# A change to a kernel

A Trainium2 kernel in raw Bass. Each change is traced through the code before it is run; then its result is given, and at the end why.

## The inputs

From the reference program:

~~~python
kernel_name = 'mk_gnn_preln_d1_gnn_r8_8262ed'
_drawn_inputs = setup_inputs
def setup_inputs(seed: int=0):
    np.random.seed(seed)
    _w = jnp.asarray
    def _rec_inputs():
        import jax
        import jax.numpy as jnp
        _gk = jax.random.key(seed)
        x = -0.0002117 + 1 * jax.random.normal(jax.random.fold_in(_gk, 1), (6250, 512), jnp.float32)
        src = jax.random.randint(jax.random.fold_in(_gk, 2), (100000,), 0, 6250, jnp.int32)
        dst = jax.random.randint(jax.random.fold_in(_gk, 3), (100000,), 0, 6250, jnp.int32)
        _o = jnp.argsort(dst, stable=True)
        src = src[_o]
        dst = dst[_o]
        return (x, src, dst)
    x, src, dst = _rec_inputs()
    def _L0_gnn_setup():
        import jax, jax.numpy as jnp
        import numpy as np
        N = 6250
        E = 20000
        D = 512
        H = 512
        NEG_SLOPE = 0.01
        def _cheb_norm(src, dst, n):
            deg = jax.ops.segment_sum(jnp.ones((src.shape[0],), jnp.float32), src, num_segments=n)
            dinv = jnp.where(deg > 0, jax.lax.rsqrt(jnp.maximum(deg, 1.0)), 0.0)
            return -dinv[src] * dinv[dst]
        def _cheb_conv(x, src, dst, norm, W0, W1, b):
            def prop(h):
                return jax.ops.segment_sum(h[src] * norm[:, None], dst, num_segments=x.shape[0])
            out = x @ W0
            tx1 = prop(x)
            out = out + tx1 @ W1
            return out + b
        def _layer_norm(x, gamma, beta, eps=1e-05):
            mu = jnp.mean(x, axis=-1, keepdims=True)
            var = jnp.mean(jnp.square(x - mu), axis=-1, keepdims=True)
            return (x - mu) * jax.lax.rsqrt(var + eps) * gamma + beta
        key = jax.random.key(seed)
        ks = jax.random.split(key, 8)
        s_in = 1.0 / np.sqrt(D)
        s_h = 1.0 / np.sqrt(H)
        x = jax.random.normal(ks[0], (N, D), jnp.float32)
        edge_index = jax.random.randint(ks[1], (2, E), 0, N, dtype=jnp.int64)
        return {'x': x, 'W1_0': jax.random.normal(ks[2], (D, H), jnp.float32) * s_in, 'W1_1': jax.random.normal(ks[3], (D, H), jnp.float32) * s_in, 'b1': jnp.zeros((H,), jnp.float32), 'gamma': jnp.ones((H,), jnp.float32), 'beta': jnp.zeros((H,), jnp.float32), 'W2_0': jax.random.normal(ks[4], (H, H), jnp.float32) * s_h, 'W2_1': jax.random.normal(ks[5], (H, H), jnp.float32) * s_h, 'b2': jnp.zeros((H,), jnp.float32), 'edge_index': edge_index}
    _L0_gnn_all = _L0_gnn_setup()
    _L0_gnn_in = {k: v for k, v in _L0_gnn_all.items() if k in ('W1_0', 'W1_1', 'b1', 'gamma', 'beta', 'W2_0', 'W2_1', 'b2')}
    del _L0_gnn_all
    return {'x': x, 'src': src, 'dst': dst, 'L0_gnn_W1_0': _L0_gnn_in['W1_0'], 'L0_gnn_W1_1': _L0_gnn_in['W1_1'], 'L0_gnn_b1': _L0_gnn_in['b1'], 'L0_gnn_gamma': _L0_gnn_in['gamma'], 'L0_gnn_beta': _L0_gnn_in['beta'], 'L0_gnn_W2_0': _L0_gnn_in['W2_0'], 'L0_gnn_W2_1': _L0_gnn_in['W2_1'], 'L0_gnn_b2': _L0_gnn_in['b2']}
def setup_inputs(seed=0):
    import zlib
    import numpy as np
    out = dict(_drawn_inputs(seed))
    spreads = {'L0_gnn_b1': (0.0, 0.1),
     'L0_gnn_gamma': (1.0, 0.2),
     'L0_gnn_beta': (0.0, 0.1),
     'L0_gnn_b2': (0.0, 0.1)}
    factors = {}
    for name, (base, spread) in spreads.items():
        noise = np.random.default_rng([zlib.crc32(name.encode()), seed]).standard_normal(out[name].shape)
        drawn = base * np.exp(spread * noise) if base else spread * noise
        out[name] = jnp.asarray(drawn.astype(out[name].dtype))
    for name, factor in factors.items():
        out[name] = (out[name] * factor).astype(out[name].dtype)
    return out
~~~

## The kernel

This version passes the check below. Parts that the changes do not touch are left out, as marked.

~~~python
from contextlib import ExitStack
import concourse.bass as bass
from concourse import mybir
F32 = mybir.dt.float32
F32R = mybir.dt.float32r
I32 = mybir.dt.int32
U32 = mybir.dt.uint32
BF16 = mybir.dt.bfloat16
ALU = mybir.AluOpType
ACT = mybir.ActivationFunctionType
AX_X = mybir.AxisListType.X
P = 128
EPS = 1e-5
SLOPE = 0.01
class Count:
    def __init__(self, sem, base=0):
        self.sem, self.base, self.n = sem, base, 0
    def add(self, instruction):
        instruction.then_inc(self.sem, 1)
        self.n += 1
    def settle(self, engine):
        engine.wait_ge(self.sem, self.base + self.n)
def gnn_kernel(nc, x, src, dst, W10, W11, b1, gamma, beta, W20, W21, b2, out):
    N, D = x.shape
    E = src.shape[0]
    KC = D // P
    TR = 125
    NT = N // TR
    XH = 5
    NH = NT // XH
    GJ = 10
    NG = NT // GJ
    TA = 112
    EP = 125
    EC = E // EP
    HC = EC // NT
    SLOTS = 15
    CAP = SLOTS * P
    STRIDE = 1892
    NC = 53
    LAST = 110
    BASE_MAX = N - P
    STATIC = 120
    SPLIT = (0, 1, 2, 3, 6, 7, 9, 10, 14)
    NS = len(SPLIT)
    NBUF = 9
    NB = 3
    GW = 5
    TILE_SHIFT = 22
    TILE_MUL = -(-2**TILE_SHIFT // NT)
    assert NT * TR == N and NT == GJ * NG and NT == XH * NH and GJ % XH == 0 and EP * EC == E and HC * NT == EC
    assert HC % 2 == 0 and NT % 2 == 0 and NC % 2 == 1 and NS % NB == 0 and SLOTS % GW == 0
    assert (NC - 2) * STRIDE + CAP < E and (NC - 1) * STRIDE + CAP >= E and STATIC * (NC - 2) + P >= N - LAST
    for node in range(N):
        exact = node * TILE_MUL
        for near in (exact * (1 - 2.0**-23), exact * (1 + 2.0**-23)):
            assert int(near) >> TILE_SHIFT == node // NT and near < 2**31
    table = [nc.dram_tensor(f"table{n}", [N, D], F32, kind="Internal").ap() for n in range(2)]
    node_scales = nc.dram_tensor("node_scales", [N, 4], F32, kind="Internal").ap()
    ctx = ExitStack()
    with ctx:
        def sb(name, shape, dt=F32):
            return ctx.enter_context(nc.sbuf_tensor(name, shape, dt))
        def sem(name):
            return ctx.enter_context(nc.semaphore(name))
        arena = sb("arena", [P, NT * D])
        nodes = arena[0:TR, :].rearrange("p (t n) -> p t n", n=D)
        def room(first, count):
            return arena[:, first * D:(first + count) * D].rearrange("p (c n) -> p c n", n=D)
        rows = [room(u * SLOTS, SLOTS) for u in range(2)]
        weights_2 = [room(2 * SLOTS + k * KC, KC) for k in range(2)]
# ... lines 72 to 75 left out
        stage, txs, txT = [room(at_own + 4 + n, 1)[:, 0, :] for n in range(3)]
        gen_rows = room(at_own + 7, 1)[0:EP, 0, :]
        assert at_own + 8 <= NT
        high = [sb(f"high{a}", [P, D], F32R)[:, :] for a in range(NBUF)]
        low = [sb(f"low{a}", [P, D], F32R)[:, :] for a in range(NBUF)]
# ... lines 81 to 91 left out
        loc_now = sb("loc_now", [P, 2, SLOTS])
        src_i = sb("src_i", [EP, EC], I32)
        dst_f = sb("dst_f", [EP, EC])
        work = sb("work", [P, XH + 2, D])
        node_vec = sb("node_vec", [TR, 12, NT])
        scal_all = sb("scal_all", [TR, NT, 4])
        scal = sb("scal", [P, NC * 4])
# ... lines 99 to 105 left out
        nxt_i = sb("nxt_i", [EP, 1], I32)
# ... lines 107 to 112 left out
        base_i = sb("base_i", [1, NC], I32)
# ... lines 114 to 121 left out
        room_d = weights_1[1][:, :, :].rearrange("p a b -> p (a b)")
        rhot = room_c[0:EP, 0:TR * HC].bitcast(BF16).rearrange("p (u g n c) -> p u g n c", u=2, n=TR, c=2)
        qhot = room_d[0:EP, 0:NT * HC].bitcast(BF16).rearrange("p (u g n c) -> p u g n c", u=2, n=NT, c=2)
        r_b = room_d[0:EP, NT * HC:NT * HC + EC // 2].bitcast(BF16)
        q_b = room_d[0:EP, NT * HC + EC // 2:NT * HC + EC].bitcast(BF16)
        iota_n = room_d[0:EP, NT * HC + EC:NT * HC + EC + TR].bitcast(BF16).rearrange("p (n c) -> p n c", c=2)
        junk = work[0:TR, 0:XH, :].rearrange("p a b -> p (a b)").bitcast(BF16).rearrange("p (j n) -> p j n", n=D)
        scratch = work[0:EP, XH:XH + 2, :].rearrange("p a b -> p (a b)")
        tmp1 = scratch[:, 0:EC].bitcast(I32)
        sortcmp = scratch[:, 0:EC]
        dst_i = dst_f[:, :].bitcast(I32)
        dst_slots = loc_all[:, :].bitcast(I32)
        ps = [ctx.enter_context(nc.psum_tensor(f"ps{n}", [P, 512], F32)) for n in range(8)]
        tx_ps, tr_ps, mm_ps, high_ps = [ps[0], ps[1]], ps[2], [ps[3], ps[4]], [ps[5], ps[6], ps[7]]
        hist_ps, misc_ps = ps[5], ps[6]
        s_src, s_dst, s_nxt, s_edges = sem("src_in"), sem("dst_in"), sem("nxt_in"), sem("chunk_edges_in")
        s_w = [sem(f"w{L}_in") for L in range(2)]
        s_vec = sem("bias_gamma_beta_in")
        s_iota = sem("iota_done")
        s_const = sem("constants_done")
        s_setup = sem("setup_steps")
        s_x = [sem(f"x_in{h}") for h in range(NH)]
        s_sums, s_mean, s_ssq = sem("row_sums_ready"), sem("mean_ready"), sem("row_squares_ready")
# ... lines 145 to 148 left out
        s_deg1, s_sqdeg = sem("deg_ready"), sem("sqrt_deg_ready")
        s_scales, s_scal_out = sem("node_scales_ready"), sem("node_scales_out")
        s_norm, s_ha, s_hd = sem("norm_ready"), sem("scalar_h_ready"), sem("vector_h_ready")
        s_viol, s_violsum = sem("viol_ready"), sem("viol_in_psum")
        s_base, s_basesum, s_flag = sem("base_ready"), sem("base_in_psum"), sem("flag_ready")
        s_idx, s_dsts = sem("edge_src_in"), sem("edge_dst_in")
        s_loc = sem("loc_ready")
        s_tab = sem("table0_out")
        s_gath = [[sem(f"slot_rows_in{u}_{c}") for c in range(SLOTS)] for u in range(2)]
        s_pass, s_dpass, s_apass = sem("pool_passed"), sem("vector_passed"), sem("scalar_passed")
        s_idxc = sem("idx_copied")
        s_locc = sem("loc_copied")
        s_hot = sem("hot_ready")
        s_slot = sem("slot_summed")
        s_tx = sem("tx_in_psum")
        s_txs = sem("txs_ready")
        s_t1, s_txT = sem("txT_in_psum"), sem("txT_ready")
        s_own = [sem(f"own_rows_in{u}") for u in range(2)]
        s_scal = sem("scales_in")
        s_t2, s_ownT = sem("ownT_in_psum"), sem("ownT_ready")
        s_do, s_d1 = sem("own_dense_done"), sem("dense_in_psum")
        s_epi = sem("epilogue_steps")
        s_evar, s_estd = sem("epi_var_ready"), sem("epi_std_ready")
        s_hips, s_high, s_low = sem("high_in_psum"), sem("high_ready"), sem("low_ready")
        s_h1 = sem("h1_ready")
        s_slope, s_hs1 = sem("sloped_ready"), sem("hs1_ready")
        s_tab1 = sem("table1_out")
        s_xr = [sem(f"residual_in{u}") for u in range(2)]
        s_res = sem("residual_added")
        s_fin = sem("out_ready")
        s_out = sem("out_out")
# ... lines 180 to 184 left out
        def col(a, t):
            return a[:, bass.ds(t, 1)]
        def split_no(L, i, c):
            return (L * NC + i) * NS + SPLIT.index(c)
        def last_use(L, i, a):
            if a >= NBUF:
                return (L * NC + i + 2) * SLOTS + SPLIT[a - NBUF] + 1
            before = max(b for b in range(NS) if b % NBUF == a)
            return (L * NC + i + 1) * SLOTS + SPLIT[before] + 1
        def scale(i, n):
            return scal[:, bass.ds(i * 4 + n, 1)]
        def use_no(L, u, h):
            return L * ((NC + 1) // 2 if u == 0 else NC // 2) + h
        def hot_of(u, c):
            return hots[:, (u * SLOTS + c) * P:(u * SLOTS + c + 1) * P]
        K_EPI = 5
        def chunks_of(engine, step):
            step(0, 0, 0)
            step(1, 1, 0)
            with engine.Fori(0, NC // 2 - 2) as k:
                step(2 * k + 2, 0, k + 1)
                step(2 * k + 3, 1, k + 1)
            for i in range(NC - 3, NC):
                step(i, i % 2, i // 2)
        def at_least(i, n):
            return not isinstance(i, int) or i >= n
        def at_most(i, n):
            return not isinstance(i, int) or i <= n
        @block.sync
        def _(sp):
            x_rows = x.rearrange("(p t) n -> p t n", t=NT)
            table_rows = table[0].rearrange("(p t) n -> p t n", t=NT)
            parts = ((0, TA), (TA, TR))
            sp.dma_start(src_i[:, :], src.rearrange("(p c) -> p c", p=EP)).then_inc(s_src, 16)
            for h in range(NH):
                for n0, n1 in parts:
                    sp.dma_start(nodes[n0:n1, h * XH:(h + 1) * XH, :],
                                 x_rows[n0:n1, h * XH:(h + 1) * XH, :]).then_inc(s_x[h], 16)
            def edge_slots(array, target, s):
                sp.dma_start(target[:, 0:(NC - 1) * SLOTS].rearrange("p (k c) -> p k c", c=SLOTS),
                             bass.AP(array.tensor, 0, [[SLOTS, P], [STRIDE, NC - 1], [1, SLOTS]])).then_inc(s, 16)
                sp.dma_start(target[:, (NC - 1) * SLOTS:NC * SLOTS],
                             array[E - CAP:E].rearrange("(p c) -> p c", c=SLOTS)).then_inc(s, 16)
            edge_slots(dst, dst_slots, s_dsts)
            edge_slots(src, idx_all, s_idx)
            sp.wait_ge(s_scales, 1)
            sp.dma_start(node_scales.rearrange("(p t) c -> p (t c)", t=NT),
                         scal_all[:, :, :].rearrange("p t c -> p (t c)")).then_inc(s_scal_out, 16)
            for h in range(NH):
                sp.wait_ge(s_ha, 3 * (h + 1))
                sp.wait_ge(s_hd, 2 * (h + 1))
                for n0, n1 in parts:
                    sp.dma_start(table_rows[n0:n1, h * XH:(h + 1) * XH, :],
                                 nodes[n0:n1, h * XH:(h + 1) * XH, :]).then_inc(s_tab, 16)
            for k, w in enumerate((W10, W11)):
                sp.dma_start(weights[0][k][:, :, :], w.rearrange("(k p) n -> p k n", p=P)).then_inc(s_w[0], 16)
            def first_node(i):
                return sp.value_load(base_i[0:1, bass.ds(i, 1)], min_val=0, max_val=BASE_MAX)
            def load_own(L, i, u):
                sp.dma_start(own[u], table[L][bass.ds(first_node(i), P), :]).then_inc(s_own[u], 16)
            def load_residual(i, u):
                sp.dma_start(xin[u], x[bass.ds(first_node(i), P), :]).then_inc(s_xr[u], 16)
            def store_chunk(array, i, s):
                if isinstance(i, int) and i == NC - 1:
                    sp.dma_start(array[N - LAST:N, :], stage[P - LAST:P, :]).then_inc(s, 16)
                else:
                    sp.dma_start(array[bass.ds(first_node(i), P), :], stage).then_inc(s, 16)
            sp.wait_ge(s_base, 1)
            sp.wait_ge(s_tab, 2 * 16 * NH)
            for L in range(2):
                if L == 1:
                    sp.wait_ge(s_tab1, 16 * (NC + 1))
                load_own(L, 0, 0)
                load_own(L, 1, 1)
                if L == 0:
                    for target, array in ((bias1, b1), (gam, gamma), (bet, beta), (bias2, b2)):
                        sp.dma_start(target, array.partition_broadcast(P)).then_inc(s_vec, 16)
                else:
                    load_residual(0, 0)
                    load_residual(1, 1)
                sp.wait_ge(s_t2, L * NC + 1)
                load_own(L, 2, 0)
                sp.wait_ge(s_t2, L * NC + 2)
                load_own(L, 3, 1)
                if L == 0:
                    for k, w in enumerate((W20, W21)):
                        sp.dma_start(weights[1][k], w.rearrange("(k p) n -> p k n", p=P)).then_inc(s_w[1], 16)
                array, s, s_ready = (out, s_out, s_fin) if L else (table[1], s_tab1, s_hs1)
                def done(i, u):
                    if at_most(i, NC - 5):
                        sp.wait_ge(s_t2, L * NC + i + 3)
                        load_own(L, i + 4, u)
                    sp.wait_ge(s_ready, i + 3)
                    store_chunk(array, i, s)
                    if L == 1 and at_most(i, NC - 3):
                        load_residual(i + 2, u)
                with sp.Fori(0, NC // 2 - 2) as k:
                    done(2 * k, 0)
                    done(2 * k + 1, 1)
                for i in range(NC - 5, NC):
                    done(i, i % 2)
            sp.wait_ge(s_out, 16 * (NC + 1))
        @block.gpsimd
        def _(pool):
            nc.gpsimd.iota(iota_i[:, :], pattern=[[1, P]], base=0, channel_multiplier=0).then_inc(s_iota, 1)
            nc.gpsimd.iota(part_i[:, :], pattern=[[1, 1]], base=0, channel_multiplier=1).then_inc(s_iota, 1)
            bad = {}
            def gather_chunk(L, i, u):
                n = L * NC + i
                pool.wait_ge(s_idxc, n + 1)
                for c in range(SLOTS):
                    if c % GW == 0:
                        pool.wait_ge(s_slot, n * SLOTS + c + GW)
                        pool.sem_inc(s_pass, 1)
                    nc.gpsimd.indirect_dma_start(
                        out=rows[u][:, c, :], out_offset=None, in_=table[L][:, :],
                        in_offset=bass.IndirectOffsetOnAxis(ap=idx_now[:, u, c:c + 1].bitcast(U32), axis=0),
                    ).then_inc(s_gath[u][c], 16)
                with pool.If(bad["pool"] > 0):
                    with pool.Fori(0, EC) as e:
                        m = n * EC + e
                        pool.wait_ge(s_gmm, m + 1)
                        nc.gpsimd.tensor_copy(gen_idx[:, :], src_i[:, bass.ds(e, 1)]).then_inc(s_gidx, 1)
                        pool.wait_ge(s_gidx, m + 1)
                        pool.sem_inc(s_pass, 1)
                        nc.gpsimd.indirect_dma_start(
                            out=gen_rows, out_offset=None, in_=table[L][:, :],
                            in_offset=bass.IndirectOffsetOnAxis(ap=gen_idx[:, 0:1].bitcast(U32), axis=0),
                        ).then_inc(s_ggath, 16)
                    pool.wait_ge(s_gmm, (n + 1) * EC + 1)
                    pool.sem_inc(s_pass, 1)
                    nc.gpsimd.inc_swdge_sem([s_ggath], [16 * EC], mode="sub")
                    pool.sem_inc(s_greset, 1)
            pool.wait_ge(s_base, 1)
            pool.wait_ge(s_scal_out, 16)
            with pool.Fori(0, NC) as i:
                first = pool.value_load(base_i[0:1, bass.ds(i, 1)], min_val=0, max_val=BASE_MAX)
                pool.dma_start(scal[:, bass.ds(i * 4, 4)],
                               node_scales[bass.ds(first, P), :]).then_inc(s_scal, 16)
            pool.wait_ge(s_flag, 1)
            bad["pool"] = pool.value_load(flag_i[0:1, 0:1], min_val=0, max_val=1)
            pool.wait_ge(s_tab, 2 * 16 * NH)
            for L in range(2):
                if L == 1:
                    pool.wait_ge(s_tab1, 16 * (NC + 1))
                with pool.Fori(0, NC // 2) as k:
                    gather_chunk(L, 2 * k, 0)
                    gather_chunk(L, 2 * k + 1, 1)
                gather_chunk(L, NC - 1, 0)
        @block.scalar
        def _(act):
            act.dma_start(dst_i, dst.rearrange("(p c) -> p c", p=EP)).then_inc(s_dst, 16)
            act.wait_ge(s_setup, 1)
            with nc.allow_non_contiguous_dma(reason="single edges of the edge list"):
                act.dma_start(nxt_i[0:EP - 1, :],
                              dst[EC:E].rearrange("(p c) -> p c", c=EC)[:, 0:1]).then_inc(s_nxt, 16)
                act.dma_start(edge_i[0:1, 0, 0:NC - 2],
                              dst[0:(NC - 2) * STRIDE].rearrange("(k c) -> c k", c=STRIDE)[STRIDE - 1:STRIDE, :]
                              ).then_inc(s_edges, 16)
                act.dma_start(edge_i[0:1, 0, NC - 2:NC - 1],
                              dst[E - CAP - 1:E - CAP].rearrange("(k c) -> k c", c=1)).then_inc(s_edges, 16)
                act.dma_start(edge_i[0:1, 1, 0:NC - 2],
                              dst[CAP:CAP + (NC - 2) * STRIDE].rearrange("(k c) -> c k", c=STRIDE)[0:1, :]
                              ).then_inc(s_edges, 16)
                act.dma_start(edge_i[0:1, 1, NC - 2:NC - 1],
                              dst[CAP + (NC - 2) * STRIDE:CAP + (NC - 2) * STRIDE + 1].rearrange("(k c) -> k c", c=1)
                              ).then_inc(s_edges, 16)
            def row_sums(g):
                for j in range(GJ):
                    t = g * GJ + j
                    if j % XH == 0:
                        act.wait_ge(s_x[t // XH], 32)
                    last = nc.scalar.activation(nodes[:, t, :], nodes[:, t, :], ACT.Copy, accum_out=col(row_sum, t))
                last.then_inc(s_sums, 1)
            def row_squares(g):
                act.wait_ge(s_mean, g + 1)
                if g:
                    act.wait_ge(s_ssq, g)
                for j in range(GJ):
                    t = g * GJ + j
                    last = nc.scalar.activation(junk[:, j, :], nodes[:, t, :], ACT.Square, bias=col(nmean, t),
                                                accum_out=col(row_ssq, t))
                last.then_inc(s_ssq, 1)
            def take_stds(g):
                act.wait_ge(s_var, g + 1)
                nc.scalar.activation(row_std[:, g * GJ:(g + 1) * GJ], row_veps[:, g * GJ:(g + 1) * GJ],
                                     ACT.Sqrt).then_inc(s_std, 1)
# ... lines 372 to 374 left out
                    row_sums(g + 1)
                row_squares(g)
                if g >= 1:
                    take_stds(g - 1)
            take_stds(NG - 1)
            act.wait_ge(s_deg1, 1)
            nc.scalar.activation(sqdeg, deg1, ACT.Sqrt).then_inc(s_sqdeg, 1)
            act.wait_ge(s_norm, 1)
            for h in range(NH):
                for t in range(h * XH, h * XH + 3):
                    nc.scalar.activation(nodes[:, t, :], nodes[:, t, :], ACT.Relu, bias=col(bias_all, t),
                                         scale=col(scale_all, t)).then_inc(s_ha, 1)
            def copy_idx(L, i, u):
                nc.scalar.copy(idx_now[:, u, :], idx_all[:, bass.ds(i * SLOTS, SLOTS)]).then_inc(s_idxc, 1)
            def make_high(L, i, u, h, which):
                for c in which:
                    a = SPLIT.index(c)
                    s = split_no(L, i, c)
                    act.wait_ge(s_gath[u][c], 16 * (use_no(L, u, h) + 1))
                    if not isinstance(s, int) or s >= NB:
                        act.wait_ge(s_low, s - NB + 1)
                    nc.scalar.copy(high_ps[a % NB][:, :].bitcast(F32R), rows[u][:, c, :]).then_inc(s_hips, 1)
                    act.wait_ge(s_slot, last_use(L, i, a))
                    nc.scalar.copy(high[a % NBUF], rows[u][:, c, :]).then_inc(s_high, 1)
            def take_tx(L, i, u):
                n = L * NC + i
                act.wait_ge(s_tx, n + 1)
                act.wait_ge(s_t1, n + 1)
                act.sem_inc(s_apass, 1)
                nc.scalar.activation(txs, tx_ps[u][:, :], ACT.Copy, scale=scale(i, 0)).then_inc(s_txs, 1)
            def copy_txT(L, i):
                n = L * NC + i
                act.wait_ge(s_t1, n + 2)
                act.wait_ge(s_d1, n + 1)
                nc.scalar.copy(txT, tr_ps[:, :]).then_inc(s_txT, 1)
            def copy_own(L, i, u):
                n = L * NC + i
                act.wait_ge(s_t2, n + 1)
                if L == 1 and not at_least(i, 1):
                    act.wait_ge(s_do, n + 1)
                elif at_least(i, 2) or L == 1:
                    act.wait_ge(s_do, n)
                nc.scalar.copy(ownT[u], tr_ps[:, :]).then_inc(s_ownT, 1)
            def take_std(i):
                act.wait_ge(s_evar, i + 1)
                nc.scalar.activation(std[:, 0:1], veps[:, 0:1], ACT.Sqrt).then_inc(s_estd, 1)
            def make_sloped(i, u):
                act.wait_ge(s_h1, i + 1)
                if at_least(i, 1):
                    act.wait_ge(s_hs1, i + 2)
                act.sem_inc(s_apass, 1)
                nc.scalar.activation(sloped, mm_ps[u][:, :], ACT.Copy, scale=scale(i, 3)).then_inc(s_slope, 1)
            def layer(L):
                def act_step(i, u, h):
                    def highs(a0, a1):
                        make_high(L, i, u, h, SPLIT[a0:a1])
                    highs(0, 2)
                    copy_own(L, i, u)
                    if L == 0 and at_least(i, 2):
                        take_std(i - 2)
                    highs(2, 4)
                    if L == 0 and at_least(i, 2):
                        make_sloped(i - 2, u)
                    highs(4, 6)
                    if at_least(i, 1):
                        if L == 0 and isinstance(i, int) and i == 1:
                            act.wait_ge(s_scal, 16 * NC)
                        take_tx(L, i - 1, 1 - u)
                    highs(6, 8)
                    if at_least(i, 1):
                        copy_txT(L, i - 1)
                    highs(8, NS)
                    if at_most(i, NC - 3):
                        for c in range(SLOTS):
                            if c not in SPLIT:
                                act.wait_ge(s_gath[u][c], 16 * (use_no(L, u, h) + 1))
                        copy_idx(L, i + 2, u)
                copy_idx(L, 0, 0)
                copy_idx(L, 1, 1)
# ... lines 454 to 470 left out
        def _(dve):
            setup = Count(s_setup)
            dve.sem_inc(s_hist, 2)
            dve.sem_inc(s_slot, 2 * SLOTS)
# ... lines 475 to 482 left out
            dve.sem_inc(s_out, 16)
            setup.add(nc.vector.memset(nxt_i[:, :], N))
            setup.add(nc.vector.memset(ones[:, :], 1.0))
            setup.add(nc.vector.memset(ones_row[:, :], 1.0))
            setup.add(nc.vector.memset(zeros_b[:, :], 0.0))
            setup.add(nc.vector.memset(scal_all[:, :, :], 0.0))
            setup.add(nc.vector.memset(chunk_f[:, :, :], 0.0))
            dve.wait_ge(s_iota, 2)
            setup.add(nc.vector.tensor_copy(iota_f[:, :], iota_i[:, :]))
            setup.add(nc.vector.tensor_copy(part_f[:, :], part_i[:, :]))
            setup.settle(dve)
            nc.vector.tensor_scalar(ident[:, :], iota_f[:, :], part_f[:, 0:1], None,
                                    ALU.is_equal).then_inc(s_const, 1)
            def edge_ids():
                dve.wait_ge(s_src, 16)
                setup.add(nc.vector.tensor_scalar(tmp1, src_i[:, :], float(TILE_MUL), None, ALU.mult))
                setup.settle(dve)
                setup.add(nc.vector.tensor_single_scalar(tmp1, tmp1, TILE_SHIFT, ALU.logical_shift_right))
                setup.settle(dve)
                setup.add(nc.vector.tensor_copy(r_b, tmp1))
                setup.add(nc.vector.scalar_tensor_tensor(out=q_b, in0=tmp1, scalar=-float(NT), in1=src_i[:, :],
                                                         op0=ALU.mult, op1=ALU.add))
                setup.add(nc.vector.tensor_copy(iota_n, iota_f[0:EP, 0:TR].unsqueeze(2).to_broadcast([EP, TR, 2])))
                setup.settle(dve)
            def order():
                dve.wait_ge(s_dst, 16)
                setup.add(nc.vector.tensor_copy(dst_f[:, :], dst_i))
                dve.wait_ge(s_nxt, 16)
                setup.add(nc.vector.tensor_copy(viol[:, 1:2], nxt_i[:, :]))
                setup.settle(dve)
                setup.add(nc.vector.tensor_tensor(sortcmp[:, 0:EC - 1], dst_f[:, 0:EC - 1], dst_f[:, 1:EC],
                                                  ALU.is_gt))
                setup.add(nc.vector.tensor_tensor(sortcmp[:, EC - 1:EC], dst_f[:, EC - 1:EC], viol[:, 1:2],
                                                  ALU.is_gt))
                setup.settle(dve)
                nc.vector.reduce_max(viol[:, 0:1], sortcmp, AX_X).then_inc(s_viol, 1)
            def bases():
                K = NC - 1
                begin, end, after = chunk_f[:, 0, :], chunk_f[:, 1, 0:K], chunk_f[:, 2, 0:K]
                width, clipped, fixed = chunk_f[:, 3, 0:K], chunk_f[:, 4, :], chunk_f[:, 5, :]
                dve.wait_ge(s_edges, 64)
                setup.add(nc.vector.tensor_copy(begin[:, 1:NC], edge_i[:, 0, :]))
                setup.add(nc.vector.tensor_copy(after, edge_i[:, 1, :]))
                setup.settle(dve)
                setup.add(nc.vector.tensor_scalar(begin[:, 1:NC], begin[:, 1:NC], 1.0, None, ALU.add))
                setup.settle(dve)
                setup.add(nc.vector.tensor_copy(end[:, 0:K - 1], begin[:, 1:K]))
                setup.add(nc.vector.memset(end[:, K - 1:K], float(N - LAST)))
                setup.settle(dve)
                setup.add(nc.vector.tensor_tensor(width, end, begin[:, 0:K], ALU.subtract))
                setup.add(nc.vector.tensor_tensor(flags[:, K:2 * K], end, after, ALU.is_gt))
                setup.add(nc.vector.tensor_scalar(flags[:, 2 * K:3 * K], begin[:, 0:K], float(BASE_MAX), None,
                                                  ALU.is_gt))
                setup.add(nc.vector.tensor_scalar(flags[:, 3 * K:3 * K + 1], begin[:, K:NC], float(N - LAST), None,
                                                  ALU.is_gt))
                setup.add(nc.vector.tensor_scalar_min(clipped[:, 0:K], begin[:, 0:K], float(BASE_MAX)))
                setup.add(nc.vector.memset(clipped[:, K:NC], float(BASE_MAX)))
                setup.add(nc.vector.tensor_scalar(fixed, iota_f[0:1, 0:NC], float(STATIC), float(BASE_MAX), ALU.mult,
                                                  ALU.min))
                setup.settle(dve)
                setup.add(nc.vector.tensor_scalar(flags[:, 0:K], width, float(P), None, ALU.is_gt))
                dve.wait_ge(s_violsum, 1)
                setup.add(nc.vector.tensor_copy(flags[:, 3 * K + 1:3 * K + 2], misc_ps[0:1, 128:129]))
                setup.add(nc.vector.tensor_tensor(fixed, fixed, clipped, ALU.subtract))
                setup.settle(dve)
                setup.add(nc.vector.reduce_max(flag_f[:, 0:1], flags[:, :], AX_X))
                setup.settle(dve)
                setup.add(nc.vector.tensor_scalar(flag_f[:, 1:2], flag_f[:, 0:1], 0.0, None, ALU.is_gt))
                setup.settle(dve)
                nc.vector.tensor_copy(flag_i[:, :], flag_f[:, 1:2]).then_inc(s_flag, 1)
                setup.add(nc.vector.scalar_tensor_tensor(out=begin, in0=fixed, scalar=flag_f[:, 1:2], in1=clipped,
                                                         op0=ALU.mult, op1=ALU.add))
                setup.settle(dve)
                nc.vector.tensor_copy(base_i[:, :], begin).then_inc(s_base, 1)
            def hist_hots(t, u):
                columns = bass.ds(t * HC, HC)
                dve.wait_ge(s_hist, t + 1)
                for to, n, ids in ((rhot, TR, r_b), (qhot, NT, q_b)):
                    nc.vector.tensor_tensor(
                        to[:, u], iota_n[:, 0:n, :].unsqueeze(1).to_broadcast([EP, HC // 2, n, 2]),
                        ids[:, columns].rearrange("p (g c) -> p g c", c=2).unsqueeze(2).to_broadcast(
                            [EP, HC // 2, n, 2]), ALU.is_equal).then_inc(s_hhot, 1)
            def of_group(a, g):
                return a[:, g * GJ:(g + 1) * GJ]
            def group_mean(g):
                dve.wait_ge(s_sums, g + 1)
                nc.vector.tensor_scalar(of_group(nmean, g), of_group(row_sum, g), -1.0 / D, None,
                                        ALU.mult).then_inc(s_mean, 1)
            def group_var(g):
                dve.wait_ge(s_ssq, g + 1)
                nc.vector.tensor_scalar(of_group(row_veps, g), of_group(row_ssq, g), 1.0 / D, EPS, ALU.mult,
                                        ALU.add).then_inc(s_var, 1)
            def group_rstd(g):
                dve.wait_ge(s_std, g + 1)
                nc.vector.reciprocal(of_group(rstd, g), of_group(row_std, g)).then_inc(s_rstd, 1)
            edge_ids()
            MEAN_AT, VAR_AT, RSTD_AT = (12, 20, 28, 36, 44), (20, 28, 36, 44, 48), (28, 36, 44, 48, 50)
            for t in range(NT):
                hist_hots(t, t % 2)
                if t == 34:
                    order()
                if t == 39:
                    bases()
                for g in range(NG):
                    if MEAN_AT[g] == t:
                        group_mean(g)
                    if VAR_AT[g] == t:
                        group_var(g)
                    if RSTD_AT[g] == t:
                        group_rstd(g)
            group_rstd(NG - 1)
            post = Count(s_post)
            dve.wait_ge(s_histend, 1)
            nc.vector.tensor_scalar_max(deg1, hist_ps[0:TR, 0:NT], 1.0).then_inc(s_deg1, 1)
            post.add(nc.vector.tensor_scalar(hasdeg, hist_ps[0:TR, 0:NT], 0.0, None, ALU.is_gt))
            dve.wait_ge(s_sqdeg, 1)
            post.add(nc.vector.reciprocal(dinv, sqdeg))
# ... lines 600 to 628 left out
            dve.wait_ge(s_flag, 1)
            bad = dve.value_load(flag_i[0:1, 0:1], min_val=0, max_val=1)
            def copy_loc(L, i, u):
                n = L * NC + i
                if isinstance(i, int) and i == 0:
                    dve.wait_ge(s_slot, (L * NC + 2) * SLOTS)
                else:
                    dve.wait_ge(s_slot, (n + 1) * SLOTS)
                nc.vector.tensor_copy(loc_now[:, u, :], loc_all[:, bass.ds(i * SLOTS, SLOTS)]).then_inc(s_locc, 1)
                dve.wait_ge(s_locc, n + 1)
            def hots_of(u, first, end):
                for c in range(first, end):
                    nc.vector.tensor_scalar(hot_of(u, c), iota_f[:, :], loc_now[:, u, c:c + 1], None,
                                            ALU.is_equal).then_inc(s_hot, 1)
            def make_low(L, i, u, c):
                a = SPLIT.index(c)
                dve.wait_ge(s_hips, split_no(L, i, c) + 1)
                dve.wait_ge(s_slot, last_use(L, i, a))
                nc.vector.tensor_tensor(low[a % NBUF], rows[u][:, c, :], high_ps[a % NB][:, :],
                                        ALU.subtract).then_inc(s_low, 1)
            def general(L, i):
                n = L * NC + i
                with dve.If(bad > 0):
                    with dve.Fori(0, EC) as e:
                        m = n * EC + e
                        dve.wait_ge(s_gmm, m + 1)
                        nc.vector.tensor_tensor(gen_loc[:, :], dst_f[:, bass.ds(e, 1)],
                                                base_f[0:EP, bass.ds(i, 1)], ALU.subtract).then_inc(s_gloc, 1)
                        dve.wait_ge(s_gloc, m + 1)
                        nc.vector.tensor_scalar(gen_hot[:, :], iota_f[0:EP, :], gen_loc[:, 0:1], None,
                                                ALU.is_equal).then_inc(s_ghot, 1)
# ... lines 660 to 675 left out
            def norm1(i, u, epi):
                dve.wait_ge(s_estd, i + 1)
                epi.add(nc.vector.reciprocal(veps[:, 1:2], std[:, 0:1]))
                epi.settle(dve)
                nc.vector.scalar_tensor_tensor(out=mm_ps[u][:, :], in0=mm_ps[u][:, :], scalar=veps[:, 1:2],
                                               in1=bet, op0=ALU.mult, op1=ALU.add).then_inc(s_h1, 1)
                assert epi.n == K_EPI
            def finish1(i, u):
                dve.wait_ge(s_slope, i + 1)
                dve.wait_ge(s_tab1, 16 * (i + 1))
                dve.sem_inc(s_dpass, 1)
                nc.vector.scalar_tensor_tensor(out=stage, in0=mm_ps[u][:, :], scalar=scale(i, 2), in1=sloped,
                                               op0=ALU.mult, op1=ALU.max).then_inc(s_hs1, 1)
            def finish2(i, u, h):
                dve.wait_ge(s_d1, NC + i + 2)
                dve.wait_ge(s_xr[u], 16 * (h + 1))
                dve.sem_inc(s_dpass, 1)
                nc.vector.scalar_tensor_tensor(out=mm_ps[u][:, :], in0=mm_ps[u][:, :], scalar=scale(i, 1),
                                               in1=xin[u], op0=ALU.mult, op1=ALU.add).then_inc(s_res, 1)
                dve.wait_ge(s_res, i + 1)
                dve.wait_ge(s_out, 16 * (i + 1))
                nc.vector.tensor_tensor(stage, mm_ps[u][:, :], bias2, ALU.add).then_inc(s_fin, 1)
# ... lines 698 to 700 left out
                    def lows(a0, a1):
                        for c in SPLIT[a0:a1]:
                            make_low(L, i, u, c)
                    def next_hots(c0, c1):
                        if more:
                            hots_of(1 - u, c0, c1)
# ... lines 707 to 748 left out
        def _(pe):
            def transposes(to, source):
                for k in range(KC):
                    last = nc.tensor.transpose(to[:, k * P:(k + 1) * P], source[:, k * P:(k + 1) * P], ident[:, :])
                return last
            def dense(to, source, w, start, stop):
                for k in range(KC):
                    last = nc.tensor.matmul(to[:, :], source[:, k * P:(k + 1) * P], w[:, k, :],
                                            start=start and k == 0, stop=stop and k == KC - 1)
                return last
            def histogram(t, u):
                pe.wait_ge(s_hhot, 2 * t + 2)
                for c in range(HC):
                    last = nc.tensor.matmul(hist_ps[0:TR, 0:NT], rhot[:, u, c // 2, :, c % 2],
                                            qhot[:, u, c // 2, :, c % 2], start=False, stop=False)
                last.then_inc(s_hist, 1)
            pe.wait_ge(s_const, 1)
            nc.tensor.matmul(hist_ps[:, 0:NT], zeros_b[:, 0:P], zeros_b[:, 0:NT], start=True, stop=False)
            for t in range(36):
                histogram(t, t % 2)
            pe.wait_ge(s_viol, 1)
            nc.tensor.matmul(misc_ps[0:1, 128:129], viol[:, 0:1], ones[0:EP, 0:1], start=True,
                             stop=True).then_inc(s_violsum, 1)
            for t in range(36, 42):
                histogram(t, t % 2)
            pe.wait_ge(s_base, 1)
            nc.tensor.matmul(misc_ps[:, 192:192 + NC], ones_row[:, :], chunk_f[:, 0, :], start=True,
                             stop=True).then_inc(s_basesum, 1)
            with pe.Fori(21, NT // 2) as k:
                histogram(2 * k, 0)
                histogram(2 * k + 1, 1)
            nc.tensor.matmul(hist_ps[:, 0:NT], zeros_b[:, 0:P], zeros_b[:, 0:NT], start=False,
                             stop=True).then_inc(s_histend, 1)
            pe.wait_ge(s_flag, 1)
            bad = pe.value_load(flag_i[0:1, 0:1], min_val=0, max_val=1)
            zero_row = zeros_b[:, 0:1].to_broadcast([P, D])
            def close(L, i, u):
                n = L * NC + i
                with pe.If(bad > 0):
                    pe.wait_ge(s_greset, n + 1)
                    nc.tensor.matmul(tx_ps[u][:, :], zeros_b[:, :], zero_row, start=True, stop=False)
                    with pe.Fori(0, EC) as e:
                        m = n * EC + e
                        pe.wait_ge(s_ggath, 16 * (e + 1))
                        pe.wait_ge(s_ghot, m + 1)
                        nc.tensor.matmul(tx_ps[u][:, :], gen_hot[:, :], gen_rows, start=False,
                                         stop=False).then_inc(s_gmm, 1)
# ... lines 796 to 798 left out
            def transpose_tx(L, i):
                pe.wait_ge(s_txs, L * NC + i + 1)
                if at_most(i, NC - 2):
                    pe.wait_ge(s_ownT, L * NC + i + 2)
                transposes(tr_ps, txs).then_inc(s_t1, 1)
            def transpose_own(L, i, u, h):
                if at_least(i, 2):
                    pe.wait_ge(s_txT, L * NC + i - 1)
                elif i == 1:
                    pe.wait_ge(s_ownT, L * NC + 1)
                elif L == 1:
                    pe.wait_ge(s_txT, NC)
                pe.wait_ge(s_own[u], 16 * (use_no(L, u, h) + 1))
                transposes(tr_ps, own[u]).then_inc(s_t2, 1)
            def dense_own(L, i, u):
                pe.wait_ge(s_fin if L else s_hs1, i + 1)
                pe.wait_ge(s_ownT, L * NC + i + 1)
                dense(mm_ps[u], ownT[u], weights[L][0], True, False).then_inc(s_do, 1)
            def dense_tx(L, i, u):
                pe.wait_ge(s_txT, L * NC + i + 1)
                dense(mm_ps[u], txT, weights[L][1], False, True).then_inc(s_d1, 1)
            def layer(L):
                def slots(i, u, h, c0, c1):
                    n = L * NC + i
                    for c in range(c0, c1):
                        hot = hot_of(u, c)
                        pe.wait_ge(s_hot, n * SLOTS + c + 1)
                        if c in SPLIT:
                            a = SPLIT.index(c)
                            pe.wait_ge(s_high, split_no(L, i, c) + 1)
                            nc.tensor.matmul(tx_ps[u][:, :], hot, high[a % NBUF], start=c == 0, stop=False)
                            pe.wait_ge(s_low, split_no(L, i, c) + 1)
                            last = nc.tensor.matmul(tx_ps[u][:, :], hot, low[a % NBUF], start=False, stop=c == SLOTS - 1)
                        else:
                            pe.wait_ge(s_gath[u][c], 16 * (use_no(L, u, h) + 1))
                            last = nc.tensor.matmul(tx_ps[u][:, :], hot.bitcast(F32), rows[u][:, c, :],
                                                    start=c == 0, stop=c == SLOTS - 1)
# ... lines 836 to 853 left out
                dense_tx(L, NC - 1, 0)
            pe.wait_ge(s_w[0], 32)
            layer(0)
            pe.wait_ge(s_w[1], 32)
            pe.wait_ge(s_hs1, NC + 2)
            layer(1)
_INS = ['x', 'src', 'dst', 'L0_gnn_W1_0', 'L0_gnn_W1_1', 'L0_gnn_b1', 'L0_gnn_gamma', 'L0_gnn_beta',
        'L0_gnn_W2_0', 'L0_gnn_W2_1', 'L0_gnn_b2']
def kernel(**inputs):
# ... lines 863 to 868 left out
    for name in _INS:
        a = _np.ascontiguousarray(inputs[name])
        arrays[f"in_{name}_dram"] = a
        args.append(nc.dram_tensor(f"in_{name}_dram", a.shape, _mybir.dt.from_np(a.dtype), kind="ExternalInput").ap())
    shape = inputs['x'].shape
    args.append(nc.dram_tensor("out_0_dram", shape, _mybir.dt.from_np(_np.dtype("float32")),
# ... lines 875 to 879 left out
~~~

## The check

Each version is built for the chip and then run in the instruction-level simulator with its race detector on. The run must end, and the outputs must be finite and agree with the reference within bounds. A version can fail by a data race, a semaphore race, a deadlock, NaN or inf, wrong values, a read of memory that it has not written, or a refusal by the build. The simulator fills memory that was never written with NaN and refuses most reads of bytes that still belong to an earlier tile.

## Change 1, to the kernel above

~~~diff
--- before.py
+++ after.py
@@ -45,6 +45,7 @@
     NS = len(SPLIT)
     NBUF = 9
     NB = 3
+    HALF = (NC + 1) // 2
     GW = 5
     TILE_SHIFT = 22
     TILE_MUL = -(-2**TILE_SHIFT // NT)
@@ -164,7 +165,7 @@
         s_txs = sem("txs_ready")
         s_t1, s_txT = sem("txT_in_psum"), sem("txT_ready")
         s_own = [sem(f"own_rows_in{u}") for u in range(2)]
-        s_scal = sem("scales_in")
+        s_scal, s_scal2 = sem("first_scales_in"), sem("last_scales_in")
         s_t2, s_ownT = sem("ownT_in_psum"), sem("ownT_ready")
         s_do, s_d1 = sem("own_dense_done"), sem("dense_in_psum")
         s_epi = sem("epilogue_steps")
@@ -215,7 +216,11 @@
             x_rows = x.rearrange("(p t) n -> p t n", t=NT)
             table_rows = table[0].rearrange("(p t) n -> p t n", t=NT)
             parts = ((0, TA), (TA, TR))
-            sp.dma_start(src_i[:, :], src.rearrange("(p c) -> p c", p=EP)).then_inc(s_src, 16)
+            src_rows = src.rearrange("(p c) -> p c", p=EP)
+            for n0, n1 in parts:
+                sp.dma_start(src_i[n0:n1, :], src_rows[n0:n1, :]).then_inc(s_src, 16)
+            sp.wait_ge(s_dst, 32)
+            sp.wait_ge(s_edges, 64)
             for h in range(NH):
                 for n0, n1 in parts:
                     sp.dma_start(nodes[n0:n1, h * XH:(h + 1) * XH, :],
@@ -317,7 +322,7 @@
                     pool.sem_inc(s_greset, 1)
             pool.wait_ge(s_base, 1)
             pool.wait_ge(s_scal_out, 16)
-            with pool.Fori(0, NC) as i:
+            with pool.Fori(0, HALF) as i:
                 first = pool.value_load(base_i[0:1, bass.ds(i, 1)], min_val=0, max_val=BASE_MAX)
                 pool.dma_start(scal[:, bass.ds(i * 4, 4)],
                                node_scales[bass.ds(first, P), :]).then_inc(s_scal, 16)
@@ -333,11 +338,7 @@
                 gather_chunk(L, NC - 1, 0)
         @block.scalar
         def _(act):
-            act.dma_start(dst_i, dst.rearrange("(p c) -> p c", p=EP)).then_inc(s_dst, 16)
-            act.wait_ge(s_setup, 1)
             with nc.allow_non_contiguous_dma(reason="single edges of the edge list"):
-                act.dma_start(nxt_i[0:EP - 1, :],
-                              dst[EC:E].rearrange("(p c) -> p c", c=EC)[:, 0:1]).then_inc(s_nxt, 16)
                 act.dma_start(edge_i[0:1, 0, 0:NC - 2],
                               dst[0:(NC - 2) * STRIDE].rearrange("(k c) -> c k", c=STRIDE)[STRIDE - 1:STRIDE, :]
                               ).then_inc(s_edges, 16)
@@ -349,6 +350,12 @@
                 act.dma_start(edge_i[0:1, 1, NC - 2:NC - 1],
                               dst[CAP + (NC - 2) * STRIDE:CAP + (NC - 2) * STRIDE + 1].rearrange("(k c) -> k c", c=1)
                               ).then_inc(s_edges, 16)
+                act.wait_ge(s_setup, 1)
+                act.dma_start(nxt_i[0:EP - 1, :],
+                              dst[EC:E].rearrange("(p c) -> p c", c=EC)[:, 0:1]).then_inc(s_nxt, 16)
+            dst_rows = dst.rearrange("(p c) -> p c", p=EP)
+            for n0, n1 in ((0, TA), (TA, EP)):
+                act.dma_start(dst_i[n0:n1, :], dst_rows[n0:n1, :]).then_inc(s_dst, 16)
             def row_sums(g):
                 for j in range(GJ):
                     t = g * GJ + j
@@ -384,6 +391,12 @@
                 for t in range(h * XH, h * XH + 3):
                     nc.scalar.activation(nodes[:, t, :], nodes[:, t, :], ACT.Relu, bias=col(bias_all, t),
                                          scale=col(scale_all, t)).then_inc(s_ha, 1)
+            act.wait_ge(s_base, 1)
+            act.wait_ge(s_scal_out, 16)
+            with act.Fori(HALF, NC) as i:
+                first = act.value_load(base_i[0:1, bass.ds(i, 1)], min_val=0, max_val=BASE_MAX)
+                act.dma_start(scal[:, bass.ds(i * 4, 4)],
+                              node_scales[bass.ds(first, P), :]).then_inc(s_scal2, 16)
             def copy_idx(L, i, u):
                 nc.scalar.copy(idx_now[:, u, :], idx_all[:, bass.ds(i * SLOTS, SLOTS)]).then_inc(s_idxc, 1)
             def make_high(L, i, u, h, which):
@@ -438,7 +451,8 @@
                     highs(4, 6)
                     if at_least(i, 1):
                         if L == 0 and isinstance(i, int) and i == 1:
-                            act.wait_ge(s_scal, 16 * NC)
+                            act.wait_ge(s_scal, 16 * HALF)
+                            act.wait_ge(s_scal2, 16 * (NC - HALF))
                         take_tx(L, i - 1, 1 - u)
                     highs(6, 8)
                     if at_least(i, 1):
@@ -494,7 +508,7 @@
             nc.vector.tensor_scalar(ident[:, :], iota_f[:, :], part_f[:, 0:1], None,
                                     ALU.is_equal).then_inc(s_const, 1)
             def edge_ids():
-                dve.wait_ge(s_src, 16)
+                dve.wait_ge(s_src, 32)
                 setup.add(nc.vector.tensor_scalar(tmp1, src_i[:, :], float(TILE_MUL), None, ALU.mult))
                 setup.settle(dve)
                 setup.add(nc.vector.tensor_single_scalar(tmp1, tmp1, TILE_SHIFT, ALU.logical_shift_right))
@@ -505,7 +519,7 @@
                 setup.add(nc.vector.tensor_copy(iota_n, iota_f[0:EP, 0:TR].unsqueeze(2).to_broadcast([EP, TR, 2])))
                 setup.settle(dve)
             def order():
-                dve.wait_ge(s_dst, 16)
+                dve.wait_ge(s_dst, 32)
                 setup.add(nc.vector.tensor_copy(dst_f[:, :], dst_i))
                 dve.wait_ge(s_nxt, 16)
                 setup.add(nc.vector.tensor_copy(viol[:, 1:2], nxt_i[:, :]))
@@ -579,9 +593,9 @@
             MEAN_AT, VAR_AT, RSTD_AT = (12, 20, 28, 36, 44), (20, 28, 36, 44, 48), (28, 36, 44, 48, 50)
             for t in range(NT):
                 hist_hots(t, t % 2)
-                if t == 34:
+                if t == 5:
                     order()
-                if t == 39:
+                if t == 9:
                     bases()
                 for g in range(NG):
                     if MEAN_AT[g] == t:
@@ -764,17 +778,17 @@
                 last.then_inc(s_hist, 1)
             pe.wait_ge(s_const, 1)
             nc.tensor.matmul(hist_ps[:, 0:NT], zeros_b[:, 0:P], zeros_b[:, 0:NT], start=True, stop=False)
-            for t in range(36):
+            for t in range(7):
                 histogram(t, t % 2)
             pe.wait_ge(s_viol, 1)
             nc.tensor.matmul(misc_ps[0:1, 128:129], viol[:, 0:1], ones[0:EP, 0:1], start=True,
                              stop=True).then_inc(s_violsum, 1)
-            for t in range(36, 42):
+            for t in range(7, 12):
                 histogram(t, t % 2)
             pe.wait_ge(s_base, 1)
             nc.tensor.matmul(misc_ps[:, 192:192 + NC], ones_row[:, :], chunk_f[:, 0, :], start=True,
                              stop=True).then_inc(s_basesum, 1)
-            with pe.Fori(21, NT // 2) as k:
+            with pe.Fori(6, NT // 2) as k:
                 histogram(2 * k, 0)
                 histogram(2 * k + 1, 1)
             nc.tensor.matmul(hist_ps[:, 0:NT], zeros_b[:, 0:P], zeros_b[:, 0:NT], start=False,
~~~

### Trace

1. The hunks, in order.
 - `HALF = (NC + 1) // 2` = 27 is added.
 - `s_scal` is joined by a new semaphore, `s_scal2`.
 - Sync: the `src_i` load is split at row 112 (two DMAs, 32 on `s_src`), then new waits `s_dst >= 32` and `s_edges >= 64` precede the x loads.
 - Pool: the scale loop covers 0..26 only.
 - Scalar: the edge loads go first, then the `s_setup` wait and `nxt_i`, then `dst_i` in two parts on `s_dst`.
 - Scalar: after the Relu loop, waits on `s_base` and `s_scal_out`, then a Fori over 27..52 loading `scal`, counted on `s_scal2`.
 - Scalar at i == 1: waits `s_scal >= 432` and `s_scal2 >= 416`.
 - Vector: `s_src >= 32`, `s_dst >= 32`, and `order()`/`bases()` move to t = 5 and t = 9.
 - Tensor: the viol matmul moves after 7 histograms, the base matmul after 12, and the Fori starts at 6.

2. Who else waits on `s_src`, `s_dst`, `s_scal`? `src_i` is read in `edge_ids` after `s_src >= 32`, and by Pool in the general path, gated by `s_flag`, which follows. `dst_i` is read in `order()` after 32. Both halves must be complete for 32, since each contributes 16. Rows [0,112) and [112,125) tile 125. Pool's and vector's later readers of `scal` (in the printed lines `finish1`, `finish2`) are ordered through scalar: `finish1` waits `s_slope`, and `make_sloped(0)` comes at step 2, after the i == 1 wait. `finish2` belongs to layer 1, later still. For `finish1` and `finish2`, closed by program order on scalar plus `s_slope`.

3. Could the reordered startup deadlock? Sync waits `s_dst >= 32` and `s_edges >= 64`. Scalar issues four edge DMAs (64), waits `s_setup >= 1`, then nxt and dst. `s_setup` is first raised by `setup.add(nc.vector.memset(nxt_i...))`, which follows only `sem_inc`s on vector. The vector stream does not wait on sync before that memset. No cycle. Lines 475 to 482 are left out, and the printed neighbours are increments.

4. Does `s_setup >= 1` mean the `nxt_i` memset is done? The first increment comes from that memset, and vector is FIFO. The wait still stands directly before the DMA that overwrites `nxt_i`. The edge loads, now ahead of the wait, write `edge_i`. Does any setup memset touch `edge_i`? The printed memsets are `nxt_i`, `ones`, `ones_row`, `zeros_b`, `scal_all`, `chunk_f`; none is `edge_i`. `edge_i` is read in `bases()` after `s_edges >= 64`. The declaration of `edge_i` lies in the left-out lines; its name and its own indices show a separate [1, 2, NC-1] buffer. Its element 52 positions, 0..50 and 51, are all loaded for both halves. Closed.

5. Memory sharing for `dst_i`. `dst_i` is a bitcast of `dst_f`; `tensor_copy(dst_f, dst_i)` converts in place, as before. Its reads in `sortcmp` come after settle. At t = 5, `order()` writes `sortcmp`, which is `scratch` = `work[0:EP, XH:XH+2]`. What else uses `scratch`? `tmp1` in `edge_ids`, done and settled. `junk` is `work[:, 0:XH]`, disjoint. EC = 800 fits in 1024. The `viol` buffer is written in `order()`: columns 0 and 1, and column 0 is read by the matmul after `s_viol >= 1`. No clash with histogram data.

6. Vector and tensor orders for the early steps. `hist_hots(t)` waits `s_hist >= t+1`, with 2 seeded; histogram(t) raises it to t+3. So hist_hots(t) needs histogram(t-2).
 - Vector: hots 0..5, then `order()`, raising `s_viol`. hots(5) needs histogram 3.
 - Tensor: histograms 0..6, then waits `s_viol`. histogram(6) needs hots(6), which vector issues after `order()` and which needs histogram(4). Fine.
 - Vector: hots 6..9, then `bases()`. hots(9) needs histogram 7. Tensor runs histogram 7 after the viol matmul, whose wait `order()` has already satisfied.
 - `bases()` waits `s_violsum >= 1`: tensor reaches it after histogram(6), needing hots(6), issued. Good.
 - Tensor: histograms 7..11, then `s_base`. histogram(10) and (11) need hots(10), (11), issued after `bases()`, needing histogram 8 and 9. Good.
 - Fori from 6: t = 12..49. Parity matches: 2k even goes to u = 0; static t = 11 used u = 1. The total is 12 + 38 = 50.

7. PSUM. `misc_ps` is ps[6], written by matmul at column 128 with start, then read by vector after `s_violsum`. The basesum matmul writes 192..244 in the same bank; it waits `s_base`, raised after the vector read. `hist_ps` is ps[5], another bank, so its open accumulation survives a start in bank 6. The reader of column 192.. (`base_f`) lies in the left-out lines after the histogram and can use `s_basesum`. Are there bank conflicts of tensor on ps[6] with later scalar copies to `high_ps`? Those start after scalar's Relu work, later than `s_norm`; the order is unchanged and matmuls moved earlier only.

8. `chunk_f` row 0 is read by the basesum matmul after `s_base >= 1`. `begin`'s write is settled before `base_i`. `flags` and the index counts are unchanged by the move. `Count` `setup` sums are relative to base 0 and settle in program order; moving calls only changes totals consistently. Does anybody else wait on a fixed `s_setup` value? Only scalar's wait of 1.

9. `bases()` at t = 9 needs `s_edges >= 64`, `s_nxt >= 16`, `s_dst >= 32`: all issued by scalar before `row_sums`. Scalar's `row_sums` waits `s_x >= 32`, from sync after `s_dst` and `s_edges`. No cycle. MEAN_AT starts at 12: group_mean(0) needs `s_sums`, raised after x blocks 0 and 1; scalar needs nothing from vector for them beyond `s_setup >= 1`. The left-out lines 372 to 374 do not change.

10. `s_flag` and `s_base` now rise early. Pool waits `s_base`, `s_scal_out` first, and does not use `flag_i` until after. Sync waits `s_scales` before. Does early `s_base` remove an ordering hidden before? Tensor's `value_load` of `flag_i` waits `s_flag`. Sync's `value_load(base_i)` waits `s_base`. Fine.

11. The new scalar loop. `base_i` is read after `s_base >= 1`. `node_scales` is read after `s_scal_out >= 16`; sync issues that store after `s_scales >= 1`, before waiting on `s_ha`, and scalar's Sqrt and Relu work stands ahead of this wait, so the wait cannot block it. `scal` columns 108..211 are disjoint from Pool's 0..107. Base values ≤ BASE_MAX = 6122, plus 128 = 6250 in bounds. Is the runtime-bound DMA legal on scalar? Scalar is an HWDGE issuer, and sync already does DMAs with a dynamic DRAM offset. 26 × 16 = 416 equals the wait. Several DMAs share `s_scal2`, yet only the full sum is awaited, so no partial fill can pass.

12. Could the new wait delay scalar into a cycle? It comes after all `s_ha` increments, and sync's table stores need those and vector's `s_hd`. Vector's h work needs `s_norm` only as far as printed. `s_scal_out` completes independently of the table stores. Pool's gathers wait `s_idxc`, raised by scalar's `copy_idx` after the loop. No cycle.

13. Semaphore capacity: one more is added. Counting the gather array (30), `s_x` (10) and roughly 70 to 80 others gives fewer than the 256 on the core, of which some are reserved. Does Fori with non-zero start work? `pe.Fori(21, ...)` already does.

14. Does the x load into `nodes` clash with anything early? `arena` holds x in partitions 0..124; `rhot`/`qhot` sit in `room_c` and `room_d`, the latter a view of `weights_1[1]`. These were filled while x loaded before; the x load is now later, which changes only timing. Whether those rooms lie outside the arena is in left-out lines, and histograms already ran past x arrival in the original. The overlap hazard is not altered.

15. `edge_slots` writes `dst_slots`, a bitcast of `loc_all`, and `idx_all`. Their consumer waits are unchanged. HWDGE DMA of 13 partitions gives k = 13, and the sequencer supplies the rest, so each DMA still yields 16.

16. Weighing: every moved read has its counted wait, and the early viol/base handshake runs free of a cycle. The riskiest new access is the scalar-issued load of `scal` columns 108..211, closed by `act.wait_ge(s_scal2, 16 * (NC - HALF))` and by `s_scal_out`. The residual risk lies in the left-out vector lines. The forecast is a pass.

Verdict before the run: it passes the check (chance of passing: 87 in 100).

### Result

The version passed the check. It also gave the right result on a Trainium2 chip.

## Why change 1 passed

A near version failed with a semaphore race:

~~~text
SemaphoreRace: DVE (I-2755) waits for semaphore $101 dst_in >= 16, which can be met by Activation (I-1328) (incremented it to 16) and also by Activation (I-1329) (incremented it to 32): on hardware the wait may pass after either.
~~~

From that version to this one:

~~~diff
--- before.py
+++ after.py
@@ -166,5 +166,5 @@
         s_t1, s_txT = sem("txT_in_psum"), sem("txT_ready")
         s_own = [sem(f"own_rows_in{u}") for u in range(2)]
-        s_scal = sem("scales_in")
+        s_scal, s_scal2 = sem("first_scales_in"), sem("last_scales_in")
         s_t2, s_ownT = sem("ownT_in_psum"), sem("ownT_ready")
         s_do, s_d1 = sem("own_dense_done"), sem("dense_in_psum")
@@ -397,5 +397,5 @@
                 first = act.value_load(base_i[0:1, bass.ds(i, 1)], min_val=0, max_val=BASE_MAX)
                 act.dma_start(scal[:, bass.ds(i * 4, 4)],
-                              node_scales[bass.ds(first, P), :]).then_inc(s_scal, 16)
+                              node_scales[bass.ds(first, P), :]).then_inc(s_scal2, 16)
             def copy_idx(L, i, u):
                 nc.scalar.copy(idx_now[:, u, :], idx_all[:, bass.ds(i * SLOTS, SLOTS)]).then_inc(s_idxc, 1)
@@ -452,5 +452,6 @@
                     if at_least(i, 1):
                         if L == 0 and isinstance(i, int) and i == 1:
-                            act.wait_ge(s_scal, 16 * NC)
+                            act.wait_ge(s_scal, 16 * HALF)
+                            act.wait_ge(s_scal2, 16 * (NC - HALF))
                         take_tx(L, i - 1, 1 - u)
                     highs(6, 8)
@@ -519,5 +520,5 @@
                 setup.settle(dve)
             def order():
-                dve.wait_ge(s_dst, 16)
+                dve.wait_ge(s_dst, 32)
                 setup.add(nc.vector.tensor_copy(dst_f[:, :], dst_i))
                 dve.wait_ge(s_nxt, 16)
~~~

The split of the `dst_i` load was where it could most easily break. Scalar now issues two DMAs, rows 0 to 111 and 112 to 124, and each adds 16 to `s_dst`. Vector reads all 125 rows in `tensor_copy(dst_f[:, :], dst_i)`. The line that protects this read is `dve.wait_ge(s_dst, 32)`: 32 is the full sum, so neither DMA can be outstanding when it passes.

The near version kept `dve.wait_ge(s_dst, 16)`. Its message names exactly that wait: `dst_in >= 16` can be met by Activation I-1328 (to 16) or I-1329 (to 32). The deciding rule is behind the message: when a wait counts a DMA's increment, an increment of that semaphore that it did not count must be ordered after the wait or after the increments that it counted, and nothing orders the completions of these two DMAs in either way. The Trainium skill's DMA page gives the hardware ground: a DMA's 16 comes from engines that finish independently, so two DMAs in flight on one semaphore can fill a lower count while data is still missing. Before the split, one DMA made 16 the complete count.

The same diff gives the scale loads their own counts: Pool's 27 total 432 on `s_scal`, Scalar's 26 total 416 on `s_scal2`, both awaited in full. The message does not name the shared `s_scal`; whether it alone would be refused is not run.

The trace in hindsight. The forecast was right. Step 2 decided it: it adds both 16s to 32 and sees that the row ranges [0,112) and [112,125) cover all 125 rows. Step 11 did the same for `s_scal2` (26 × 16 = 416), and step 6 recounts correctly: 12 + 38 = 50 histograms, with both early handshakes free of a cycle. One remark in step 2 is false, without effect: it speaks of Pool's later readers of `scal`, but Pool only loads `scal` and never reads it. Steps 3, 4, 7, 8, 12 and 14 rested partly on left-out lines (lines between vector's seeds, the shape of `edge_i`, the reader of `base_f`, other `s_setup` waits, vector's h work, placement of the rooms), and step 13's "roughly 70 to 80 others" is a guess. The pass and the correct chip result settle those doubts for this input; the general path is not shown to have run.

To carry over. When one load is split into several DMAs on the same semaphore, raise every consumer's wait to the full sum (here 16 to 32), since a lower count can be met by either DMA.
